# A change to a kernel

A Trainium2 kernel in raw Bass. Each change is traced through the code before it is run; then its result is given, and at the end why.

## The inputs

The reference program's inputs, by name, type and shape:

~~~text
x: float32 [4, 512, 256]
ctx_1024: float32 [4, 512, 256]
g_xattn: float32 [1]
g_ffn: float32 [1]
L0_xattn_Wq: float32 [256, 256]
L0_xattn_bq: float32 [256]
L0_xattn_Wk: float32 [256, 256]
L0_xattn_bk: float32 [256]
L0_xattn_Wv: float32 [256, 256]
L0_xattn_bv: float32 [256]
L0_xattn_Wo: float32 [256, 256]
L0_xattn_bo: float32 [256]
L0_ffn_w_router: float32 [256, 8]
L0_ffn_fc1_w: float32 [8, 256, 512]
L0_ffn_fc2_w: float32 [8, 256, 256]
L0_ffn_gate_w: float32 [256, 512]
L0_ffn_up_w: float32 [256, 512]
L0_ffn_down_w: float32 [512, 256]
~~~

## The kernel

This version passes the check below. Parts that the changes do not touch are left out, as marked.

~~~python
from contextlib import ExitStack
import concourse.bass as bass
from concourse import mybir
P = 128
ALU = mybir.AluOpType
ACT = mybir.ActivationFunctionType
AX = mybir.AxisListType
F32 = mybir.dt.float32
BF16 = mybir.dt.bfloat16
U32 = mybir.dt.uint32
I32 = mybir.dt.int32
def flamingo_layer(nc, x, ctxT, g_xattn, g_ffn, WqT, bq, WkT, bk, WvT, bv, WoT, bo,
                   w_router, fc1_w, fc2_w, gate_w, up_w, down_w, out):
    B, S, D = x.shape
    H = 16
    DK = D // H
    T = B * S
    NT = T // P
    TB = S // P
    DC = D // P
    E = fc1_w.shape[0]
    I2 = fc1_w.shape[2]
    IE = I2 // 2
    ISH = gate_w.shape[1]
    IC = ISH // P
    G = 4
    NG = H // G
    GROUPS = B * NG
# ... lines 29 to 33 left out
    VW = 2 * DK
    VS = DK + 1
    VROW = (H - 1) * VS + VW
# ... lines 37 to 48 left out
    with ExitStack() as stack:
        def sb(name, shape, dt=F32):
            return stack.enter_context(nc.sbuf_tensor(name, shape, dt))
        def sem(name):
            return stack.enter_context(nc.semaphore(name))
        def sems(name, n):
            return [sem(f"{name}{i}") for i in range(n)]
        ident = sb("ident", [P, P])
        before = sb("before", [P, P])
        less = sb("less", [P, 2, P], BF16)
        ones = sb("ones", [P, P])
        W = {n: sb(f"w_{n}", [P, DC, D]) for n in "qkvo"}
        wr = sb("wr", [P, DC, E])
        wgate = sb("wgate", [P, DC, ISH])
        wup = sb("wup", [P, DC, ISH])
        wdown = sb("wdown", [P, IC, D])
        fc2 = sb("fc2", [P, IE // P, E, D])
        bias_qk = sb("bias_qk", [P, 2, DC])
# ... lines 67 to 72 stand in the diff
        CH = sb("CH", [P, NT, D])
        ZERO = sb("ZERO", [P, D])
        stats = sb("stats", [P, NT, 6])
        mv = sb("mv", [P, NT, 2])
        var_eps = sb("var_eps", [P, NT])
        rstd = sb("rstd", [P, NT])
        minus_half = sb("minus_half", [P, NT])
        R1 = sb("R1", [P, 8192])
        R2 = sb("R2", [P, 8192])
        R3 = sb("R3", [P, 8192])
        R4 = sb("R4", [P, NT * VROW + 1024])
        PS = stack.enter_context(nc.psum_tensor("PS", [P, 8, 512], F32))
        fc1 = R3[:, :].rearrange("p (c e n) -> p c e n", c=DC, e=E)
        XN = R2[:, 0:2048].rearrange("p (s t d) -> p s t d", s=2, t=TB)
        XNT = R2[:, 2048:4096].rearrange("p (s c n) -> p s c n", s=2, c=DC)
        CT = R2[:, 4096:6144].rearrange("p (s c n) -> p s c n", s=2, c=DC)
        QP = R3[:, 5120:8192].bitcast(BF16).rearrange("p (j a n) -> p j a n", j=4, a=3)
        QS = [R1[:, 1024 * g:1024 * (g + 1)].bitcast(BF16).rearrange("p (h n) -> p h n", h=G) for g in range(NG)]
        KST = [R1[:, 4096 + 1024 * g:4096 + 1024 * (g + 1)].bitcast(BF16).rearrange("p (h n) -> p h n", h=G)
               for g in range(NG)]
        PT = R2[:, :].rearrange("p (k h n) -> p k h n", k=TB, h=G)
        VA = R4[:, 0:NT * VROW].rearrange("p (t w) -> p t w", t=NT)
        OT = [R4[:, NT * VROW + 512 * i:NT * VROW + 512 * (i + 1)] for i in range(2)]
# ... lines 96 to 105 stand in the diff
        XG = R4[:, 0:768].rearrange("p (s d) -> p s d", s=UN)
        XGT = R4[:, 768:1536].rearrange("p (s d) -> p s d", s=UN)
        HE = R4[:, 1536:2304].rearrange("p (s d) -> p s d", s=UN)
        HET = R4[:, 2304:3072].rearrange("p (s d) -> p s d", s=UN)
        SE = R2[:, 5120:5888].rearrange("p (s d) -> p s d", s=UN)
        YE = R2[:, 5888:6656].rearrange("p (s d) -> p s d", s=UN)
# ... lines 112 to 121 left out
        ecap = sb("ecap", [P, E])
        OH = sb("OH", [P, NT, 2, E])
        OHS = sb("OHS", [P, NT, E])
        PRE = sb("PRE", [P, NT + 1, E])
        RK = sb("RK", [P, TB, E])
# ... lines 127 to 140 left out
        pad = sb("pad", [1, E], I32)
        sc = sb("sc", [P, 4, NT])
        scg = sb("scg", [P, 2, NT])
        w_in = {n: sem(f"w_in_{n}") for n in ("q", "k", "v", "o", "router", "shared", "fc1", "fc2", "bias", "small")}
        x_in = sems("x_in", B)
        ct_in = sems("ct_in", 2)
        const_ready, consts = sem("const_ready"), sem("consts")
        scaled = sem("scaled")
        ln_stats, ln_mv, ln_ve, ln_rstd = sem("ln_stats"), sem("ln_mv"), sem("ln_ve"), sem("ln_rstd")
        xn_ready, xt_done, xnt_ready = sem("xn_ready"), sem("xt_done"), sem("xnt_ready")
        qk_done, v_done = sem("qk_done"), sem("v_done")
        less_ready = sem("less_ready")
        q1_ready, q2_ready, q3_ready = (sem(n) for n in ("q1_ready", "q2_ready", "q3_ready"))
        less1_done, less2_done = sem("less1_done"), sem("less2_done")
        qp_out = sems("qp_out", 4)
        va_ready = sem("va_ready")
        va_ones = sem("va_ones")
        ld_group = sems("ld_group", NG)
        kones = sem("kones")
        smax_done, max_ready = sem("smax_done"), sem("max_ready")
        mt_done, m1_ready, m2_ready = sem("mt_done"), sem("m1_ready"), sem("m2_ready")
# ... lines 162 to 169 stand in the diff
        zero_ready, zero_out, padded, scattered = sem("zero_ready"), sem("zero_out"), sem("padded"), sem("scattered")
        gu_done, silu_ready, hs_ready, down_done, base_ready = (sem(n) for n in ("gu_done", "silu_ready", "hs_ready", "down_done", "base_ready"))
        xg_in = sems("xg_in", UN)
        xg_t, xgt_ready, h1_done, se_ready, he_ready, he1 = (sem(n) for n in ("xg_t", "xgt_ready", "h1_done", "se_ready", "he_ready", "he1"))
        he_t, het_ready, y_done, y_ready = (sem(n) for n in ("he_t", "het_ready", "y_done", "y_ready"))
        y_out = sems("y_out", UN)
        ga_in = sems("ga_in", 2 * NGA)
        fo1, fo_ready = sem("fo1"), sem("fo_ready")
        fo_out = sems("fo_out", NGA)
# ... lines 179 to 190 left out
                step(PASSES - 1, u, False, True)
        EARLY = 4 * G
        def smax_schedule(i, kt):
            s = 4 * i + 6 + kt
            return s if s < GROUPS * G else None
        OUT_AT = TB + 1
# ... lines 197 to 203 stand in the diff
            if n < 6:
                return 7
            return (4, 5, 7)[(n - 6) % 3] if n < EARLY else 3 + n % 3
        def v_bank(t):
            return 0 if t // 2 else 6
        def early_count(b, j):
            if b < 2:
# ... lines 211 to 221 stand in the diff
            sp.dma_start(W["v"][:, :, :], WvT.rearrange("(c p) n -> p c n", p=P)).then_inc(w_in["v"], 16)
            sp.dma_start(W["k"][:, :, :], WkT.rearrange("(c p) n -> p c n", p=P)).then_inc(w_in["k"], 16)
            sp.dma_start(W["q"][:, :, :], WqT.rearrange("(c p) n -> p c n", p=P)).then_inc(w_in["q"], 16)
            sp.dma_start(CT[:, 1, :, :], ctxT[:, S:2 * S].rearrange("(c p) n -> p c n", p=P)).then_inc(ct_in[1], 16)
            for b in range(2, B):
                sp.dma_start(X[:, b * TB:(b + 1) * TB, :], x[b].rearrange("(t p) d -> p t d", p=P)).then_inc(x_in[b], 16)
            sp.dma_start(W["o"][:, :, :], WoT.rearrange("(c p) n -> p c n", p=P)).then_inc(w_in["o"], 16)
# ... lines 229 to 320 left out
        def _(pool):
# ... lines 322 to 342 left out
            nc.gpsimd.tensor_scalar(less[:, 0, :], ident[:, :], -1.0, None, ALU.mult).then_inc(less_ready, 1)
            nc.gpsimd.tensor_scalar(less[:, 1, :], ident[:, :], -4.0, None, ALU.mult).then_inc(less_ready, 1)
            pool.wait_ge(va_ones, 1)
            for b in range(B):
                pool.wait_ge(ln_ve, b + 1)
                sl = slice(b * TB, (b + 1) * TB)
                nc.gpsimd.tensor_tensor(rstd[:, sl], var_eps[:, sl], minus_half[:, sl], ALU.pow).then_inc(ln_rstd, 1)
# ... lines 350 to 352 left out
            pool.wait_ge(kones, NG)
            def rstd_second(b):
                pool.wait_ge(ln_ve, B + b + 1)
                sl = slice(b * TB, (b + 1) * TB)
                nc.gpsimd.tensor_tensor(rstd[:, sl], var_eps[:, sl], minus_half[:, sl], ALU.pow).then_inc(ln_rstd, 1)
            def scatter(b):
                pool.wait_ge(placed, b + 1)
                for t in range(b * TB, (b + 1) * TB):
# ... lines 361 to 366 stand in the diff
            rstd_second(B - 1)
            for b in range(1, B):
                scatter(b)
            pool.wait_ge(pos_y_ready, 1)
            for u in range(UN):
                pool.wait_ge(y_out[u], 16 * (SLOTS // UN))
# ... lines 373 to 380 left out
        def _(act):
            act.dma_start(X[:, 0:TB, :], x[0].rearrange("(t p) d -> p t d", p=P)).then_inc(x_in[0], 16)
            for t_, src in ((bias_qk[:, 0, :], bq), (bias_qk[:, 1, :], bk), (bv_row[:, :], bv.partition_broadcast(P))):
                act.dma_start(t_, src).then_inc(w_in["bias"], 16)
# ... lines 385 to 425 left out
            act.wait_ge(w_in["small"], 48)
            nc.scalar.activation(tg[:, :], gates[:, :], ACT.Tanh).then_inc(scaled, 1)
            def m_first(i):
                act.wait_ge(mt_done, i + 1)
                if i >= 2:
                    act.wait_ge(m_in[i % 2], 32 * (i // 2))
                nc.scalar.copy(mparts[:, i % 2, 0, :], PS[0:G * TB, 7, 0:P]).then_inc(m1_ready, 1)
            def out_copy(i):
                act.wait_ge(pv_done, TB * (i + 1))
# ... lines 435 to 440 stand in the diff
                for kt in range(TB):
                    for j in range(G):
                        act.wait_ge(st_done, G * (TB * i + kt) + j + 1)
# ... lines 444 to 478 stand in the diff
                if b == 1:
                    act.wait_ge(gap_ready, 1)
                    nc.scalar.activation(sc[:, 1, :], sc[:, 0, :], ACT.Exp).then_inc(exp_sc, 1)
            act.wait_ge(xg_t, 1)
            nc.scalar.copy(XGT[:, 0, :], PS[:, 0, 0:D]).then_inc(xgt_ready, 1)
            def hidden_copy(j, u):
                act.wait_ge(he_t, j + 1)
                nc.scalar.copy(HET[:, u, :], PS[:, 4, 0:IE]).then_inc(het_ready, 1)
            def slot_acts(it, u, first, last):
# ... lines 488 to 490 left out
                nc.scalar.activation(SE[:, u, :], PS[:, 1 + u, 0:IE], ACT.Silu).then_inc(se_ready, 1)
                if not (last and u == UN - 1):
                    act.wait_ge(xg_t, j + 2)
                    nc.scalar.copy(XGT[:, (u + 1) % UN, :], PS[:, 0, 0:D]).then_inc(xgt_ready, 1)
# ... lines 495 to 502 left out
        def _(dve):
            def layernorm(b, n0):
                sl = slice(b * TB, (b + 1) * TB)
# ... lines 506 to 512 left out
            def normalise(b, n0, dst, ready):
                dve.wait_ge(ln_rstd, n0 + b + 1)
                for t in range(TB):
                    tt = b * TB + t
                    nc.vector.tensor_scalar(dst(t), X[:, tt, :], mv[:, tt, 0:1], rstd[:, tt:tt + 1],
                                            ALU.subtract, ALU.mult).then_inc(ready, 1)
            def one_max(n):
                s, qt = divmod(n, TB)
                i, j = divmod(s, G)
                dve.wait_ge(smax_done, n + 1)
                if n % 16 == 0 and i >= 2:
                    dve.wait_ge(mt_done, i - 1)
                nc.vector.tensor_reduce(nmax[:, i % 2, j * TB + qt:j * TB + qt + 1], PS[:, smax_bank(n), :], AX.X,
                                        ALU.max, negate=True).then_inc(max_ready, 1)
# ... lines 527 to 571 left out
            def m_second(i):
                dve.wait_ge(m1_ready, i + 1)
                nc.vector.tensor_tensor(mparts[:, i % 2, 1, :], PS[0:G * TB, 7, 0:P], mparts[:, i % 2, 0, :],
                                        ALU.subtract).then_inc(m2_ready, 1)
            def denominators(i):
                dve.wait_ge(ot_t, i + 1)
                if i >= 2:
                    dve.wait_ge(ctx_ready, i - 1)
                o = PS[:, 7, :].rearrange("p (q h w) -> p q h w", q=TB, h=G)
                nc.vector.reciprocal(rden[:, i % 2, :, :], o[:, :, :, DK]).then_inc(rden_ready, 1)
            def head_out(i):
                b, g = divmod(i, NG)
                dve.wait_ge(rden_ready, i + 1)
                o = PS[:, 7, :].rearrange("p (q h w) -> p q h w", q=TB, h=G)
                nc.vector.tensor_tensor(
                    CH[:, b * TB:(b + 1) * TB, g * G * DK:(g + 1) * G * DK].rearrange("p q (h w) -> p q h w", h=G),
                    o[:, :, :, 0:DK], rden[:, i % 2, :, :].unsqueeze(3).to_broadcast([P, TB, G, DK]),
# ... lines 589 to 654 stand in the diff
                tt = slice(b * TB + 2 * h, b * TB + 2 * h + 2)
                nc.vector.scalar_tensor_tensor(out=X[:, tt, :], in0=PS[:, 6 + h, :].rearrange("p (t d) -> p t d", t=2),
                                               scalar=tg[:, 1:2], in1=X[:, tt, :], op0=ALU.mult, op1=ALU.add)\
                    .then_inc(base_ready, 1)
            chain = [0]
            def step(ins):
                chain[0] += 1
                ins.then_inc(dve_route, 1)
                dve.wait_ge(dve_route, chain[0])
# ... lines 664 to 668 left out
            def choose(b):
                tiles = range(b * TB, (b + 1) * TB)
                sl = slice(b * TB, (b + 1) * TB)
                dve.wait_ge(lg_ready, b + 1)
                many(nc.vector.max(mx8[:, t, :], LG[:, t, :]) for t in tiles)
                many(nc.vector.max_index(ix8[:, t, :], mx8[:, t, :], LG[:, t, :]) for t in tiles)
                step(nc.vector.tensor_copy(ixf[:, sl, :], ix8[:, sl, 0:2]))
                step(nc.vector.tensor_tensor(OH[:, sl, :, :], io8[:, :].unsqueeze(1).unsqueeze(1).to_broadcast([P, TB, 2, E]),
                                             ixf[:, sl, :].unsqueeze(3).to_broadcast([P, TB, 2, E]), ALU.is_equal))
                step(nc.vector.tensor_tensor(OHS[:, sl, :], OH[:, sl, 0, :], OH[:, sl, 1, :], ALU.add))
                for t in tiles:
                    ins = nc.vector.tensor_tensor(PRE[:, t + 1, :], PRE[:, t, :], OHS[:, t, :], ALU.add)
                    if t == tiles[-1]:
                        ins.then_inc(chosen, 1)
                        dve.wait_ge(chosen, b + 1)
                    else:
                        step(ins)
# ... lines 686 to 692 stand in the diff
                step(nc.vector.tensor_reduce(posf[:, sl, :], PM[:, sl, :, :], AX.X, ALU.add))
                nc.vector.tensor_copy(pos[:, sl, :], posf[:, sl, :]).then_inc(placed, 1)
# ... lines 695 to 704 stand in the diff
                    to = n + 1
                    many([nc.vector.tensor_copy(tl[:, to, 0:d], tl[:, src, 0:d]),
                          nc.vector.tensor_tensor(tl[:, to, d:E], tl[:, src, d:E], tl[:, src, 0:E - d], ALU.add)])
                    src = to
                many([nc.vector.tensor_scalar(hop[:, :], tl[0:1, 0, :], -float(P), float(CAP), ALU.mult, ALU.add),
                      nc.vector.tensor_tensor(ge[:, 0, :, :], io40[0:1, :].unsqueeze(2).to_broadcast([1, SLOTS, E]),
# ... lines 711 to 715 left out
                nc.vector.scalar_tensor_tensor(out=row[:, :], in0=io40[0:1, :], scalar=float(P), in1=rowf[:, :],
                                               op0=ALU.mult, op1=ALU.add).then_inc(table_ready, 1)
                nc.vector.tensor_scalar(eid[:, :], eidf[:, :], float(E - 1), None, ALU.min).then_inc(table_ready, 1)
            def place_results():
                step(nc.vector.tensor_tensor(shift[:, 0, :], tl[:, 3, :], tl[:, 0, :], ALU.subtract))
                step(nc.vector.scalar_tensor_tensor(out=shift[:, 1, :], in0=shift[:, 0, :], scalar=float(P), in1=ecap[:, :],
                                                    op0=ALU.mult, op1=ALU.subtract))
                step(nc.vector.tensor_tensor(PM[:, :, :, :].rearrange("p t k e -> p (t k) e"), OH[:, :, :, :].rearrange("p t k e -> p (t k) e"),
# ... lines 724 to 756 stand in the diff
            for h in range(2):
                shared_out(0, h)
            for b in range(1, BE):
                for c in range(1 if b == 1 else 0, IC):
                    hidden(b, c)
                for h in range(2):
# ... lines 763 to 769 left out
            def slot_result(it, u):
                dve.wait_ge(y_done, it * UN + u + 1)
                wait(dve, y_out[u], it * 16)
                nc.vector.tensor_copy(YE[:, u, :], PS[:, 5 + u, 0:D]).then_inc(y_ready, 1)
# ... lines 774 to 811 left out
        def _(pe):
            mm = nc.tensor.matmul
            pe.wait_ge(consts, 3)
            def rows_transpose(b):
                for c in range(DC):
# ... lines 817 to 820 left out
                    for t in range(TB):
                        last = nc.tensor.transpose(PS[:, c, t * P:(t + 1) * P], XN[:, b % 2, t, c * P:(c + 1) * P], ident[:, :])
                    last.then_inc(xt_done, 1)
            def scores_for_max(n):
                s, qt = divmod(n, TB)
# ... lines 826 to 856 left out
            for b in range(B):
# ... lines 858 to 860 left out
                for t in range(TB):
# ... lines 862 to 864 left out
                    for c in range(DC):
                        last = mm(PS[:, v_bank(t), (t % 2) * D:(t % 2 + 1) * D], CT[:, s, c, t * P:(t + 1) * P],
# ... lines 867 to 875 left out
                for j in range(4):
# ... lines 877 to 888 left out
                    for c in range(DC):
                        last = mm(PS[:, qk_bank(b, j), :], w[:, c, (j % 2) * P:(j % 2 + 1) * P], src[:, s, c, :],
# ... lines 891 to 900 left out
            def max_transpose(i):
# ... lines 902 to 904 left out
                if i >= 2:
                    pe.wait_ge(ctx_ready, i - 1)
                nc.tensor.transpose(PS[0:G * TB, 7, 0:P], nmax[:, i % 2, :], ident[:, :]).then_inc(mt_done, 1)
            def values(i, kt):
                b, g = divmod(i, NG)
                pe.wait_ge(exp_done, G * (TB * i + kt + 1))
                if kt == 0 and i:
                    pe.wait_ge(ot_ready, i)
                if kt == 0 and i == 0:
                    pe.wait_ge(va_ready, TB * B)
                for j in range(G):
                    last = mm(PS[32 * j:32 * j + VW, 6, :], VA[:, b * TB + kt, (g * G + j) * VS:(g * G + j) * VS + VW], PT[:, kt, j, :],
                              start=(kt == 0), stop=(kt == TB - 1), tile_position=(0, 32 * j))
                last.then_inc(pv_done, 1)
            def out_transpose(i):
                pe.wait_ge(ot_ready, i + 1)
                pe.wait_ge(m2_ready, min(i + 2, GROUPS))
                wait(pe, ctx_ready, i)
# ... lines 923 to 950 stand in the diff
            pe.wait_ge(q3_ready, 4 * B)
            for i in range(GROUPS):
                b, g = divmod(i, NG)
                pe.wait_ge(m_in[i % 2], 32 * (i // 2 + 1))
                if i < NG:
                    pe.wait_ge(kones, g + 1)
                def scores(kt, j):
                    n = G * (TB * i + kt) + j
                    if n >= 3:
                        pe.wait_ge(exp_done, n - 2)
                    mm(PS[:, n % 3, :], KST[g][0:KM, j, kt * P:(kt + 1) * P], QS[g][0:KM, j, :],
                       start=True, stop=True).then_inc(st_done, 1)
                for kt in range(TB):
# ... lines 964 to 974 left out
                        values(i - 1, TB - 1)
                    if kt == 1 and i:
                        out_transpose(i - 1)
                    mx[2]()
                    if kt == 2 and i + 1 < GROUPS:
# ... lines 980 to 1027 stand in the diff
                    for c in range(IC):
                        last = mm(PS[:, 6 + t // 2, (t % 2) * D:(t % 2 + 1) * D], HS[:, b % 2, c, t * P:(t + 1) * P],
# ... lines 1030 to 1077 stand in the diff
            pe.wait_ge(table_ready, 3)
            expert1 = [pe.alloc_register(f"expert1_{u}") for u in range(UN)]
            expert2 = [pe.alloc_register(f"expert2_{u}") for u in range(UN)]
            def expert_of(register):
                return bass.ds(pe.snap(register, min_val=0, max_val=E - 1), 1)
            def transpose_rows(it, u):
                pe.wait_ge(xg_in[u], (it + 1) * 16)
                wait(pe, xgt_ready, it * UN + u)
                for c in range(DC):
                    last = nc.tensor.transpose(PS[:, 0, c * P:(c + 1) * P], XG[:, u, c * P:(c + 1) * P], ident[:, :])
                last.then_inc(xg_t, 1)
            def transpose_hidden(j, u):
                pe.wait_ge(he_ready, j + 1)
                wait(pe, het_ready, j)
                for c in range(IE // P):
                    last = nc.tensor.transpose(PS[:, 4, c * P:(c + 1) * P], HE[:, u, c * P:(c + 1) * P], ident[:, :])
                last.then_inc(he_t, 1)
            def second_product(j, u):
# ... lines 1096 to 1098 left out
                for c in range(IE // P):
                    last = mm(PS[:, 5 + u, 0:D], HET[:, u, c * P:(c + 1) * P], fc2[:, c, e, :],
# ... lines 1101 to 1142 left out
def kernel(**inputs):
# ... lines 1144 to 1147 left out
    B, S, D = a['x'].shape
# ... lines 1149 to 1167 left out
~~~

## The check

Each version is built for the chip and then run in the instruction-level simulator with its race detector on. The run must end, and the outputs must be finite and agree with the reference within bounds. A version can fail by a data race, a semaphore race, a deadlock, NaN or inf, wrong values, a read of memory that it has not written, or a refusal by the build. The simulator fills memory that was never written with NaN and refuses most reads of bytes that still belong to an earlier tile. The race detector takes semaphore waits and drains, with what follows from them, as order. Queue order serves between TensorE's matmuls and transposes, except in the row-tile case below; on another engine it does not order a compute instruction's write after an earlier compute instruction's read, whatever the distance. It also counts as data races, when nothing orders them, two engines on one PSUM bank and 32-partition quadrant, reads included; two matmuls from different row tiles of one tiling mode into one bank and quadrant; and two Pool instructions in which different Q7 cores both read or both write the same 16 partitions, the cores being counted from each operand's start partition. A wait on an engine's compute instruction covers its earlier compute instructions. Most reads of SBUF or PSUM bytes last written under another tensor's name are refused, padding included.

## Change 1, to the kernel above

~~~diff
--- before.py
+++ after.py
@@ -67,6 +67,7 @@
         bias_sc = sb("bias_sc", [P, 2, DC])
         bv_row = sb("bv_row", [P, D])
         bo_row = sb("bo_row", [P, D])
+        tg_bo = sb("tg_bo", [P, D])
         gates = sb("gates", [P, 2])
         tg = sb("tg", [P, 2])
         X = sb("X", [P, NT, D])
@@ -96,10 +97,7 @@
         nmax = sb("nmax", [P, 2, G * TB])
         mparts = sb("mparts", [G * TB, 2, 2, P], BF16)
         rden = sb("rden", [P, 2, TB, G])
-        CTT = R2[:, 0:2048].rearrange("p (s c n) -> p s c n", s=2, c=DC)
-        AO = R2[:, 2048:4096].rearrange("p (s n) -> p s n", s=4)
-        CTT0 = R1[:, 5120:6144].rearrange("p (c n) -> p c n", c=DC)
-        AO0 = R1[:, 4096:5120].rearrange("p (s n) -> p s n", s=2)
+        CTT = R4[:, 0:2048].rearrange("p (s c n) -> p s c n", s=2, c=DC)
         H2T = R1[:, 0:4096].rearrange("p (c n) -> p c n", c=DC)
         SG = R2[:, 4096:5120].rearrange("p (s n) -> p s n", s=2)
         HS = R1[:, 4096:8192].rearrange("p (s c n) -> p s c n", s=2, c=IC)
@@ -162,8 +160,10 @@
         m_in = sems("m_in", 2)
         st_done, exp_done, pv_done, ot_ready = sem("st_done"), sem("exp_done"), sem("pv_done"), sem("ot_ready")
         ot_t, rden_ready, ctx_ready = sem("ot_t"), sem("rden_ready"), sem("ctx_ready")
-        ct_t, ctt_ready, wo_done, ao_ready, x1_ready = (sem(n) for n in ("ct_t", "ctt_ready", "wo_done", "ao_ready", "x1_ready"))
-        h2_ready, h2_t, h2t_ready, lg_done, lg_ready = (sem(n) for n in ("h2_ready", "h2_t", "h2t_ready", "lg_done", "lg_ready"))
+        ct_t, wo_done, x1_ready = (sem(n) for n in ("ct_t", "wo_done", "x1_ready"))
+        ctt_ready, h2t_ready = sems("ctt_ready", DC), sems("h2t_ready", DC)
+        tg_bo_ready, x_biased = sem("tg_bo_ready"), sem("x_biased")
+        h2_ready, h2_t, lg_done, lg_ready = (sem(n) for n in ("h2_ready", "h2_t", "lg_done", "lg_ready"))
         dve_route, chosen, ranked, placed = sem("dve_route"), sem("chosen"), sem("ranked"), sem("placed")
         counted, table_ready, gap_ready, exp_sc = sem("counted"), sem("table_ready"), sem("gap_ready"), sem("exp_sc")
         pos_y_ready = sem("pos_y_ready")
@@ -197,7 +197,19 @@
         M2_AT = 2 * TB + 2
         BE = B - 2
         COMBINED = ((0, 1, 2, 2), (2, 2, 2, 0))
-        AHEAD = 2
+        TAIL = TB * GROUPS - 6
+        USERS = [("ctx_t", 0, 0), ("ctx_t", 0, 1), ("wo", 0, 0), ("wo", 0, 1), ("ctx_t", 1, 0), ("ctx_t", 1, 1),
+                 ("wo", 1, 0), ("wo", 1, 1), ("h2_t", 0, 0), ("h2_t", 0, 1), ("ctx_t", 2, 0), ("ctx_t", 2, 1),
+                 ("router", 0, 0), ("wo", 2, 0), ("wo", 2, 1), ("h2_t", 1, 0), ("h2_t", 1, 1), ("rank", 0, 0),
+                 ("router", 1, 0), ("ctx_t", 3, 0), ("ctx_t", 3, 1), ("h2_t", 2, 0), ("h2_t", 2, 1),
+                 ("wo", 3, 0), ("wo", 3, 1), ("router", 2, 0), ("rank", 1, 0), ("rank", 2, 0),
+                 ("h2_t", 3, 0), ("h2_t", 3, 1), ("router", 3, 0), ("rank", 3, 0), ("count", 0, 0)]
+        def bank(kind, b, part=0):
+            return 3 + USERS.index((kind, b, part)) % 3
+        def gu_bank(n, k):
+            if n % 2 == 0:
+                return k
+            return (2, 6)[k] if n < IC else 2 + k
         def qk_bank(b, j):
             return 2 + j if b < B - 1 or j < 2 else j - 2
         def smax_bank(n):
@@ -211,11 +223,7 @@
                 return 0
             return 1 if b == 2 else 2
         def ctt(b, c):
-            return CTT[:, b % 2, c, :] if b else CTT0[:, c, :]
-        def ctt_bank(b, c):
-            return c if b else 4 + c
-        def wo_bank(b, h):
-            return 2 + h if b else 4 + h
+            return CTT[:, b % 2, c, :]
         @block.sync
         def _(sp):
             sp.dma_start(CT[:, 0, :, :], ctxT[:, 0:S].rearrange("(c p) n -> p c n", p=P)).then_inc(ct_in[0], 16)
@@ -361,6 +369,10 @@
                     for k in range(2):
                         nc.gpsimd.indirect_dma_start(slot_x, bass.IndirectOffsetOnAxis(ap=pos[:, t, k:k + 1], axis=0),
                                                      CH[:, t, :], None).then_inc(scattered, 16)
+            pool.wait_ge(xn_ready, NT)
+            pool.wait_ge(tg_bo_ready, 1)
+            for t in range(NT):
+                nc.gpsimd.tensor_tensor(X[:, t, :], X[:, t, :], tg_bo[:, :], ALU.add).then_inc(x_biased, 1)
             for b in range(B - 1):
                 rstd_second(b)
             scatter(0)
@@ -435,6 +447,14 @@
                 if i >= 2:
                     act.wait_ge(ot_t, i - 1)
                 nc.scalar.copy(OT[i % 2], PS[:, 6, :]).then_inc(ot_ready, 1)
+            def ctt_first(b):
+                act.wait_ge(ct_t, 2 * b + 1)
+                if b >= 2:
+                    act.wait_ge(wo_done, 2 * (b - 1))
+                nc.scalar.copy(ctt(b, 0), PS[:, bank("ctx_t", b, 0), :]).then_inc(ctt_ready[0], 1)
+            def h2t_first(b):
+                act.wait_ge(h2_t, 2 * b + 1)
+                nc.scalar.copy(H2T[:, 0, b * S:(b + 1) * S], PS[:, bank("h2_t", b, 0), :]).then_inc(h2t_ready[0], 1)
             for i in range(GROUPS):
                 if i == 0:
                     m_first(0)
@@ -444,35 +464,32 @@
                         if i:
                             act.wait_ge(pv_done, TB * (i - 1) + kt + 1)
                         nc.scalar.activation(PT[:, kt, j, :], PS[:, (G * (TB * i + kt) + j) % 3, :], ACT.Exp).then_inc(exp_done, 1)
+                        n = TB * i + kt - TAIL
+                        if j == 0 and n in (1, 3):
+                            ctt_first(n // 2)
+                        if j == 0 and n == 5:
+                            h2t_first(0)
+                        if j == 1 and n == 5:
+                            ctt_first(2)
                         if j == 2 and kt == 0 and i:
                             out_copy(i - 1)
                         if j == 2 and kt == 2 and i + 1 < GROUPS:
                             m_first(i + 1)
             out_copy(GROUPS - 1)
-            def ctt_first(b):
-                act.wait_ge(ct_t, 2 * b + 1)
-                if b >= 2:
-                    act.wait_ge(wo_done, 2 * (b - 1))
-                nc.scalar.copy(CTT[:, b % 2, 0, :], PS[:, 0, :]).then_inc(ctt_ready, 1)
-            def h2t_first(b):
-                act.wait_ge(h2_t, 2 * b + 1)
-                nc.scalar.copy(H2T[:, 0, b * S:(b + 1) * S], PS[:, 4, :]).then_inc(h2t_ready, 1)
             def silu(b, c):
                 n = IC * b + c
                 act.wait_ge(gu_done, n + 1)
                 if n >= 2:
                     act.wait_ge(hs_ready, n - 1)
-                nc.scalar.activation(SG[:, n % 2, :], PS[:, 2 * (n % 2), :], ACT.Silu).then_inc(silu_ready, 1)
-            for b in range(B):
-                if b:
-                    h2t_first(b - 1)
-                if b + 1 < B:
-                    ctt_first(b + 1)
-            for c in range(AHEAD):
-                silu(0, c)
-            h2t_first(B - 1)
-            for c in range(AHEAD, IC):
-                silu(0, c)
+                nc.scalar.activation(SG[:, n % 2, :], PS[:, gu_bank(n, 0), :], ACT.Silu).then_inc(silu_ready, 1)
+            h2t_first(1)
+            ctt_first(3)
+            silu(0, 0)
+            h2t_first(2)
+            silu(0, 1)
+            silu(0, 2)
+            h2t_first(3)
+            silu(0, 3)
             for b in range(1, BE):
                 for c in range(IC):
                     silu(b, c)
@@ -589,66 +606,37 @@
                     ALU.mult).then_inc(ctx_ready, 1)
             dve.wait_ge(w_in["small"], 48)
             dve.wait_ge(scaled, 3)
+            nc.vector.tensor_scalar(tg_bo[:, :], bo_row[:, :], tg[:, 0:1], None, ALU.mult).then_inc(tg_bo_ready, 1)
             def ctt_second(b):
                 dve.wait_ge(ct_t, 2 * b + 2)
                 if b >= 2:
                     dve.wait_ge(wo_done, 2 * (b - 1))
-                for c in range(DC) if b == 0 else (1,):
-                    nc.vector.tensor_copy(ctt(b, c), PS[:, ctt_bank(b, c), :]).then_inc(ctt_ready, 1)
-            def ao(n):
-                return AO[:, n % 4, :] if n >= 2 else AO0[:, n, :]
+                nc.vector.tensor_copy(ctt(b, 1), PS[:, bank("ctx_t", b, 1), :]).then_inc(ctt_ready[1], 1)
             def residual(b):
+                dve.wait_ge(x_biased, TB * (b + 1))
                 for h in range(2):
-                    n = 2 * b + h
-                    dve.wait_ge(wo_done, n + 1)
-                    if n >= 4:
-                        dve.wait_ge(x1_ready, n - 3)
+                    dve.wait_ge(wo_done, 2 * b + h + 1)
                     tt = slice(b * TB + 2 * h, b * TB + 2 * h + 2)
-                    nc.vector.tensor_tensor(ao(n).rearrange("p (t d) -> p t d", t=2),
-                                            PS[:, wo_bank(b, h), :].rearrange("p (t d) -> p t d", t=2),
-                                            bo_row[:, :].unsqueeze(1).to_broadcast([P, 2, D]), ALU.add).then_inc(ao_ready, 1)
-                    dve.wait_ge(ao_ready, n + 1)
-                    nc.vector.scalar_tensor_tensor(out=X[:, tt, :], in0=ao(n).rearrange("p (t d) -> p t d", t=2),
+                    nc.vector.scalar_tensor_tensor(out=X[:, tt, :], in0=PS[:, bank("wo", b, h), :].rearrange("p (t d) -> p t d", t=2),
                                                    scalar=tg[:, 0:1], in1=X[:, tt, :], op0=ALU.mult, op1=ALU.add)\
                         .then_inc(x1_ready, 1)
             def statistics(b):
                 dve.wait_ge(x1_ready, 2 * b + 2)
                 layernorm(b, B)
-            m_second(0)
-            for n in range(EARLY, 6 * TB):
-                one_max(n)
-            for i in range(GROUPS):
-                for kt in range(TB):
-                    s = smax_schedule(i, kt)
-                    for qt in range(TB):
-                        if s is not None:
-                            one_max(TB * s + qt)
-                        if i:
-                            n = TB * kt + qt - OUT_AT
-                            if n == 0:
-                                denominators(i - 1)
-                            elif n == 1:
-                                head_out(i - 1)
-                        if TB * kt + qt == M2_AT and i + 1 < GROUPS:
-                            m_second(i + 1)
-            ctt_second(0)
-            residual(0)
-            statistics(0)
-            denominators(GROUPS - 1)
-            head_out(GROUPS - 1)
             def h2t_second(b):
                 dve.wait_ge(h2_t, 2 * b + 2)
-                nc.vector.tensor_copy(H2T[:, 1, b * S:(b + 1) * S], PS[:, 5, :]).then_inc(h2t_ready, 1)
+                dve.wait_ge(st_done, G * TB * (GROUPS - 1 + b // 2))
+                nc.vector.tensor_copy(H2T[:, 1, b * S:(b + 1) * S], PS[:, bank("h2_t", b, 1), :]).then_inc(h2t_ready[1], 1)
             def logits(b):
                 dve.wait_ge(lg_done, b + 1)
                 nc.vector.tensor_copy(LG[:, b * TB:(b + 1) * TB, :],
-                                      PS[:, 6, 0:TB * E].rearrange("p (t e) -> p t e", t=TB)).then_inc(lg_ready, 1)
+                                      PS[:, bank("router", b), 0:TB * E].rearrange("p (t e) -> p t e", t=TB)).then_inc(lg_ready, 1)
             def hidden(b, c):
                 n = IC * b + c
                 dve.wait_ge(silu_ready, n + 1)
                 if b >= 2:
                     dve.wait_ge(down_done, 2 * (b - 1))
-                nc.vector.tensor_tensor(HS[:, b % 2, c, :], SG[:, n % 2, :], PS[:, 2 * (n % 2) + 1, :], ALU.mult)\
+                nc.vector.tensor_tensor(HS[:, b % 2, c, :], SG[:, n % 2, :], PS[:, gu_bank(n, 1), :], ALU.mult)\
                     .then_inc(hs_ready, 1)
             def shared_out(b, h):
                 dve.wait_ge(down_done, 2 * b + h + 1)
@@ -686,7 +674,7 @@
             def place(b):
                 sl = slice(b * TB, (b + 1) * TB)
                 dve.wait_ge(ranked, b + 1)
-                step(nc.vector.tensor_tensor(RK[:, :, :], PS[:, 7, b * TB * E:(b + 1) * TB * E].rearrange("p (t e) -> p t e", t=TB),
+                step(nc.vector.tensor_tensor(RK[:, :, :], PS[:, bank("rank", b), 0:TB * E].rearrange("p (t e) -> p t e", t=TB),
                                              ecap[:, :].unsqueeze(1).to_broadcast([P, TB, E]), ALU.add))
                 step(nc.vector.tensor_tensor(PM[:, sl, :, :], OH[:, sl, :, :],
                                              RK[:, :, :].unsqueeze(2).to_broadcast([P, TB, 2, E]), ALU.mult))
@@ -695,10 +683,10 @@
                 dve.wait_ge(placed, b + 1)
             def tabulate():
                 dve.wait_ge(counted, 1)
-                total = PS[:, 7, NT * E:(NT + 1) * E]
+                total = PS[:, bank("count", 0), 0:E]
                 step(nc.vector.tensor_tensor(cnt_gt[:, :, :], total.unsqueeze(2).to_broadcast([P, E, NT]),
                                              io16[:, :].unsqueeze(1).to_broadcast([P, E, NT]), ALU.is_gt))
-                nc.vector.tensor_tensor(pad[:, :], PS[0:1, 7, NT * E:(NT + 1) * E], ecap[0:1, :], ALU.add).then_inc(table_ready, 1)
+                nc.vector.tensor_tensor(pad[:, :], PS[0:1, bank("count", 0), 0:E], ecap[0:1, :], ALU.add).then_inc(table_ready, 1)
                 step(nc.vector.tensor_reduce(tl[:, 0, :], cnt_gt[:, :, :], AX.X, ALU.add))
                 src = 0
                 for n, d in enumerate((1, 2, 4)):
@@ -724,33 +712,73 @@
                                              shift[:, 1, :].unsqueeze(1).to_broadcast([P, 2 * NT, E]), ALU.mult))
                 step(nc.vector.tensor_reduce(back[:, :, :], PM[:, :, :, :], AX.X, ALU.add))
                 nc.vector.tensor_tensor(pos_y[:, :, :], posf[:, :, :], back[:, :, :], ALU.add).then_inc(pos_y_ready, 1)
+            def tail(n):
+                if n == 0:
+                    ctt_second(0)
+                if n == 1:
+                    residual(0)
+                    statistics(0)
+                if n == 2:
+                    ctt_second(1)
+                    normalised(0)
+                if n == 3:
+                    residual(1)
+                    statistics(1)
+                if n == 4:
+                    h2t_second(0)
+                    ctt_second(2)
+                    normalised(1)
+                if n == 5:
+                    logits(0)
+                    choose(0)
+                    residual(2)
+                    statistics(2)
+            def normalised(b):
+                normalise(b, B, lambda t: CH[:, b * TB + t, :], h2_ready)
             dve.wait_ge(consts, 9)
-            for b in range(B):
-                if b:
-                    residual(b)
-                    h2t_second(b - 1)
-                if b + 1 < B:
-                    ctt_second(b + 1)
-                if b:
-                    statistics(b)
-                if b:
-                    logits(b - 1)
-                normalise(b, B, lambda t: CH[:, b * TB + t, :], h2_ready)
-                if b:
-                    choose(b - 1)
-                if b >= 2:
-                    place(b - 2)
-            for c in range(AHEAD):
-                hidden(0, c)
-            h2t_second(B - 1)
-            place(B - 2)
-            hidden(0, AHEAD)
-            logits(B - 1)
-            choose(B - 1)
+            m_second(0)
+            for n in range(EARLY, 6 * TB):
+                one_max(n)
+            for i in range(GROUPS):
+                for kt in range(TB):
+                    s = smax_schedule(i, kt)
+                    for qt in range(TB):
+                        if s is not None:
+                            one_max(TB * s + qt)
+                        if i:
+                            n = TB * kt + qt - OUT_AT
+                            if n == 0:
+                                denominators(i - 1)
+                            elif n == 1:
+                                head_out(i - 1)
+                        if TB * kt + qt == M2_AT and i + 1 < GROUPS:
+                            m_second(i + 1)
+                    tail(TB * i + kt - TAIL)
+            h2t_second(1)
+            place(0)
+            denominators(GROUPS - 1)
+            head_out(GROUPS - 1)
+            normalised(2)
+            logits(1)
+            choose(1)
+            ctt_second(3)
+            h2t_second(2)
+            hidden(0, 0)
+            residual(3)
+            statistics(3)
+            logits(2)
+            place(1)
+            choose(2)
+            hidden(0, 1)
+            place(2)
+            normalised(3)
+            h2t_second(3)
+            hidden(0, 2)
+            logits(3)
+            choose(3)
             nc.vector.tensor_tensor(sc[:, 0, :], mx8[:, :, 1], mx8[:, :, 0], ALU.subtract).then_inc(gap_ready, 1)
-            for c in range(AHEAD + 1, IC):
-                hidden(0, c)
-            place(B - 1)
+            hidden(0, 3)
+            place(3)
             tabulate()
             hidden(1, 0)
             place_results()
@@ -923,28 +951,83 @@
                 for qt in range(TB):
                     last = nc.tensor.transpose(PS[:, 7, qt * P:(qt + 1) * P], OT[i % 2][:, qt * P:(qt + 1) * P], ident[:, :])
                 last.then_inc(ot_t, 1)
+            def bank_free(kind, b, part=0):
+                n = USERS.index((kind, b, part))
+                if n < 3:
+                    pe.wait_ge(max_ready, G * TB * GROUPS)
+                    return
+                kind, b, part = USERS[n - 3]
+                if kind == "ctx_t":
+                    pe.wait_ge(ctt_ready[part], b + 1)
+                if kind == "wo":
+                    pe.wait_ge(x1_ready, 2 * b + part + 1)
+                if kind == "h2_t":
+                    pe.wait_ge(h2t_ready[part], b + 1)
+                if kind == "router":
+                    pe.wait_ge(lg_ready, b + 1)
+                if kind == "rank":
+                    pe.wait_ge(placed, b + 1)
             def ctx_transpose(b):
+                pe.wait_ge(ctx_ready, NG * (b + 1))
                 for c in range(DC):
-                    pe.wait_ge(ctx_ready, NG * (b + 1))
-                    if b == 0:
-                        pe.wait_ge(max_ready, G * TB * GROUPS)
-                    else:
-                        pe.wait_ge(exp_done, G * TB * GROUPS)
-                        pe.wait_ge(ctt_ready, 2 * b)
+                    bank_free("ctx_t", b, c)
                     for t in range(TB):
-                        last = nc.tensor.transpose(PS[:, ctt_bank(b, c), t * P:(t + 1) * P], CH[:, b * TB + t, c * P:(c + 1) * P], ident[:, :])
+                        last = nc.tensor.transpose(PS[:, bank("ctx_t", b, c), t * P:(t + 1) * P],
+                                                   CH[:, b * TB + t, c * P:(c + 1) * P], ident[:, :])
                     last.then_inc(ct_t, 1)
             def out_projection(b):
                 pe.wait_ge(w_in["o"], 16)
-                pe.wait_ge(ctt_ready, 2 * (b + 1))
+                for c in range(DC):
+                    pe.wait_ge(ctt_ready[c], b + 1)
+                for h in range(2):
+                    bank_free("wo", b, h)
+                    for t in range(2):
+                        for c in range(DC):
+                            last = mm(PS[:, bank("wo", b, h), t * D:(t + 1) * D],
+                                      ctt(b, c)[:, (2 * h + t) * P:(2 * h + t + 1) * P],
+                                      W["o"][:, c, :], start=(c == 0), stop=(c == DC - 1))
+                    last.then_inc(wo_done, 1)
+            def h2_transpose(b):
+                pe.wait_ge(h2_ready, TB * (b + 1))
+                for c in range(DC):
+                    bank_free("h2_t", b, c)
+                    for t in range(TB):
+                        last = nc.tensor.transpose(PS[:, bank("h2_t", b, c), t * P:(t + 1) * P],
+                                                   CH[:, b * TB + t, c * P:(c + 1) * P], ident[:, :])
+                    last.then_inc(h2_t, 1)
+            def router(b):
+                pe.wait_ge(w_in["router"], 16)
+                for c in range(DC):
+                    pe.wait_ge(h2t_ready[c], b + 1)
+                bank_free("router", b)
                 for t in range(TB):
-                    if b:
-                        pe.wait_ge(ao_ready, 2 * (b - 1) + t // 2 + 1)
                     for c in range(DC):
-                        last = mm(PS[:, wo_bank(b, t // 2), (t % 2) * D:(t % 2 + 1) * D], ctt(b, c)[:, t * P:(t + 1) * P],
-                                  W["o"][:, c, :], start=(c == 0), stop=(c == DC - 1))
-                    if t % 2:
-                        last.then_inc(wo_done, 1)
+                        last = mm(PS[:, bank("router", b), t * E:(t + 1) * E], H2T[:, c, b * S + t * P:b * S + (t + 1) * P], wr[:, c, :],
+                                  start=(c == 0), stop=(c == DC - 1))
+                last.then_inc(lg_done, 1)
+            def rank(b):
+                sl = slice(b * TB, (b + 1) * TB)
+                at = PS[:, bank("rank", b), 0:TB * E]
+                pe.wait_ge(chosen, b + 1)
+                bank_free("rank", b)
+                mm(at, before[:, :], OHS[:, sl, :].rearrange("p t e -> p (t e)"), start=True, stop=False)
+                mm(at, ones[:, :], PRE[:, sl, :].rearrange("p t e -> p (t e)"), start=False, stop=True).then_inc(ranked, 1)
+            def tail(n):
+                if n == 0:
+                    ctx_transpose(0)
+                if n == 1:
+                    out_projection(0)
+                if n == 2:
+                    ctx_transpose(1)
+                if n == 3:
+                    out_projection(1)
+                if n == 4:
+                    h2_transpose(0)
+                    ctx_transpose(2)
+                if n == 5:
+                    router(0)
+                    out_projection(2)
+            pe.wait_ge(consts, 9)
             max_transpose(0)
             for n in range(EARLY, 6 * TB):
                 scores_for_max(n)
@@ -980,48 +1063,34 @@
                         max_transpose(i + 1)
                     scores(kt, 3)
                     mx[3]()
-                    if i == GROUPS - 1 and kt == 1:
-                        ctx_transpose(0)
-                    if i == GROUPS - 1 and kt == 3:
-                        out_projection(0)
+                    tail(TB * i + kt - TAIL)
             values(GROUPS - 1, TB - 1)
+            h2_transpose(1)
+            rank(0)
             out_transpose(GROUPS - 1)
-            def h2_transpose(b):
-                for c in range(DC):
-                    pe.wait_ge(h2_ready, TB * (b + 1))
-                    pe.wait_ge(ao_ready, 2)
-                    if b:
-                        pe.wait_ge(h2t_ready, 2 * b)
-                    for t in range(TB):
-                        last = nc.tensor.transpose(PS[:, 4 + c, t * P:(t + 1) * P], CH[:, b * TB + t, c * P:(c + 1) * P], ident[:, :])
-                    last.then_inc(h2_t, 1)
-            def router(b):
-                pe.wait_ge(w_in["router"], 16)
-                pe.wait_ge(h2t_ready, 2 * (b + 1))
-                if b:
-                    pe.wait_ge(lg_ready, b)
-                for t in range(TB):
-                    for c in range(DC):
-                        last = mm(PS[:, 6, t * E:(t + 1) * E], H2T[:, c, b * S + t * P:b * S + (t + 1) * P], wr[:, c, :],
-                                  start=(c == 0), stop=(c == DC - 1))
-                last.then_inc(lg_done, 1)
+            router(1)
             def gate_up(b, c):
                 n = IC * b + c
                 if n == 0:
                     pe.wait_ge(w_in["shared"], 48)
-                    pe.wait_ge(ctt_ready, 2 * B)
-                    pe.wait_ge(ao_ready, 2 * B)
+                    pe.wait_ge(exp_done, G * TB * GROUPS)
+                if n == 1:
+                    pe.wait_ge(ot_ready, GROUPS)
+                if n == IC + 1:
+                    pe.wait_ge(lg_ready, B)
+                if c == 0:
+                    for d in range(DC):
+                        pe.wait_ge(h2t_ready[d], b + 1)
                 if n >= 2:
                     pe.wait_ge(hs_ready, n - 1)
                 for k, w in enumerate((wgate, wup)):
                     for d in range(DC):
-                        last = mm(PS[:, 2 * (n % 2) + k, :], w[:, d, c * P:(c + 1) * P], H2T[:, d, b * S:(b + 1) * S],
+                        last = mm(PS[:, gu_bank(n, k), :], w[:, d, c * P:(c + 1) * P], H2T[:, d, b * S:(b + 1) * S],
                                   start=(d == 0), stop=(d == DC - 1))
                 last.then_inc(gu_done, 1)
             def down(b):
                 pe.wait_ge(hs_ready, IC * (b + 1))
-                pe.wait_ge(lg_ready, B)
-                pe.wait_ge(table_ready, 3)
+                pe.wait_ge(ctx_ready, GROUPS)
                 for t in range(TB):
                     if b:
                         pe.wait_ge(base_ready, 2 * (b - 1) + t // 2 + 1)
@@ -1030,48 +1099,32 @@
                                   wdown[:, c, :], start=(c == 0), stop=(c == IC - 1))
                     if t % 2:
                         last.then_inc(down_done, 1)
-            def rank(b):
-                sl = slice(b * TB, (b + 1) * TB)
-                at = PS[:, 7, b * TB * E:(b + 1) * TB * E]
-                pe.wait_ge(ctx_ready, GROUPS)
-                pe.wait_ge(chosen, b + 1)
-                if b:
-                    pe.wait_ge(placed, b)
-                mm(at, before[:, :], OHS[:, sl, :].rearrange("p t e -> p (t e)"), start=True, stop=False)
-                mm(at, ones[:, :], PRE[:, sl, :].rearrange("p t e -> p (t e)"), start=False, stop=True).then_inc(ranked, 1)
             def count():
                 pe.wait_ge(placed, B)
-                mm(PS[:, 7, NT * E:(NT + 1) * E], ones[:, :], PRE[:, NT, :], start=True, stop=True).then_inc(counted, 1)
-            pe.wait_ge(consts, 9)
-            for b in range(B):
-                if b:
-                    out_projection(b)
-                    h2_transpose(b - 1)
-                if b + 1 < B:
-                    ctx_transpose(b + 1)
-                if b == B - 1:
-                    gate_up(0, 0)
-                if b:
-                    router(b - 1)
-                if b >= 2:
-                    rank(b - 2)
-            for c in range(1, AHEAD):
-                gate_up(0, c)
-            h2_transpose(B - 1)
-            rank(B - 2)
-            gate_up(0, AHEAD)
-            router(B - 1)
-            for c in range(AHEAD + 1, IC):
-                gate_up(0, c)
-            rank(B - 1)
+                bank_free("count", 0)
+                mm(PS[:, bank("count", 0), 0:E], ones[:, :], PRE[:, NT, :], start=True, stop=True).then_inc(counted, 1)
+            gate_up(0, 0)
+            ctx_transpose(3)
+            h2_transpose(2)
+            gate_up(0, 1)
+            out_projection(3)
+            router(2)
+            rank(1)
+            gate_up(0, 2)
+            rank(2)
+            h2_transpose(3)
+            gate_up(0, 3)
+            router(3)
             gate_up(1, 0)
+            rank(3)
+            down(0)
             count()
             for b in range(1, BE):
                 if b > 1:
                     gate_up(b, 0)
                 for c in range(1, IC):
                     gate_up(b, c)
-                    if c == 1:
+                    if c == 1 and b > 1:
                         down(b - 1)
             pe.wait_ge(w_in["fc1"], 16 * DC * E // 2)
             pe.wait_ge(w_in["fc2"], 16 * (IE // P) * E // 2)
~~~

### Trace

1. The diff, hunk by hunk:
 - adds `tg_bo` [P, D] and moves `CTT` to `R4[:, 0:2048]`; drops `AO`, `AO0`, `CTT0`.
 - splits `ctt_ready` and `h2t_ready` into one semaphore per part, adds `tg_bo_ready` and `x_biased`, drops `ao_ready`.
 - adds `TAIL`, `USERS`, `bank()` (PSUM banks 3 to 5 in turn) and `gu_bank` (0,1 / 2,6 / 2,3).
 - Pool adds `tg_bo` into `X`, one instruction per tile.
 - ACT runs `ctt_first` and `h2t_first` inside the last group slots and reorders the silus.
 - DVE computes `tg_bo`, uses a one-instruction residual, moves rank and count reads to `bank(...)`, adds `tail(n)` and a new final order.
 - PE gets `bank_free`, `tail(n)`, a new order, changed `gate_up` and `down` waits, and one bank per rank.

2. Sizes. `CTT` has 2048 columns over 2·DC·512, so DC=2 and D=256; S=512, TB=4. `USERS` runs b from 0 to 3, so B=4. G=4, NG=4, GROUPS=16. Slot q = TB*i+kt runs 0 to 63, and TAIL = 64-6 = 58. `tail(0)` is slot 58 (i=14, kt=2) and `tail(5)` is slot 63 (i=15, kt=3).

3. `CTT` over `VA`. VROW = 15·17+32 = 287, so 2048 columns cover `VA` tiles 0 to 7, batches 0 and 1, last read by group 7's `values`. The first `CTT` write waits `ct_t`, incremented on PE long after those reads. `OT` starts at 4592, clear of it. The tensor name stays R4. `XG` to `HET` overlap it too; their gather lines are left out. `table_ready` comes after `counted`, which PE issues after `out_projection(3)`. No fault is visible there.

4. Pool bias. Who else touches X? `pool.wait_ge(xn_ready, NT)` waits for all 16 first-pass normalisations. `residual(b)` waits `x_biased` 4(b+1). `tg_bo` is written by DVE after `scaled` 3 and Pool waits `tg_bo_ready`. All operands start at partition 0 and lie in SBUF, so each Q7 core stays on its own partitions. The sum X + tg·bo + tg·PS is the old value. Closed.

5. `H2T` over `QS`. `H2T[:, 1, 0:1024]` lies on QS[2], read by group 14, and `H2T[:, 1, 1024:2048]` on QS[3], read by group 15. `dve.wait_ge(st_done, G * TB * (GROUPS - 1 + b // 2))` gives 240 for b=0,1 and 256 for b=2,3. Part 0 lies on QS[0] and QS[1] (groups 12, 13), already finished when ACT has waited for group 15's scores. Closed by those waits.

6. The hand-over from score maxima to `USERS`. `smax_schedule` ends with s=63 at slot 57. Users 0 to 2 wait `max_ready` 256, all of which DVE can give by slot 57 before its own `tail(0)`. Closed.

7. The tail, by hand, in order on each engine. PE issues the scores of slot q, then `tail(q-58)`. ACT does `exp` for j=0 and then its tail copy.
 - PE `tail(0)`: `ctx_t` 0, users 0 and 1. DVE `tail(0)` copies part 1; ACT copies part 0 at n=1, after exp j=0 of slot 59.
 - PE `tail(1)`: `wo` 0, users 2 and 3. User 3 waits user 0, `ctt_ready[0]` ≥ 1. ACT gives it in slot 59, whose scores PE issued before `tail(1)`. It proceeds.
 - PE `tail(2)`: users 4 and 5 wait `ctt_ready[1]` ≥ 1 and `x1_ready` ≥ 1. DVE `tail(0)` and `tail(1)` give them.
 - PE `tail(3)`: users 6 and 7 wait `x1_ready` ≥ 2 and user 4's `ctt_ready[0]` ≥ 2. ACT does `ctt_first(1)` at n=3, the same slot. It proceeds.

8. PE `tail(4)`, slot 62: `h2_transpose(0)` then `ctx_transpose(2)`.
 - `h2_t` 0,0 is user 8 and waits user 5, `ctt_ready[1]` ≥ 2: given.
 - `h2_t` 0,1 is user 9 and waits user 6, `x1_ready` ≥ 3: given by DVE `tail(3)`.
 - `ctx_t` 2,0 is user 10 and waits user 7, `x1_ready` ≥ 4: given.
 - `ctx_t` 2,1 is user 11 and waits user 8, `("h2_t", 0, 0)`: `pe.wait_ge(h2t_ready[part], b + 1)` is `h2t_ready[0]` ≥ 1.

 Who gives that count? Only `h2t_first` increments `h2t_ready[0]`. Its first call is `if j == 0 and n == 5: h2t_first(0)`, in ACT slot 63. Before it, ACT executes `act.wait_ge(st_done, G * (TB * i + kt) + j + 1)` with 4·63+1 = 253.

9. Can `st_done` reach 253 while PE sits in `tail(4)`? Each score matmul adds 1; score n=252 is `scores(3, 0)` of i=15. PE's loop body for kt=2 ends `scores(kt, 3)`, `mx[3]()`, `tail(TB * i + kt - TAIL)`, so at `tail(4)` exactly 63·4 = 252 scores have been issued. Lines 964 to 974 are left out; could they issue a score of slot 63 early? Such a call would come before the printed `scores(2, 3)`, and ACT would then take its count for that earlier score, breaking ACT's numbered waits and bank order. The printed fourth score of each slot fixes the order. So PE waits for ACT's copy, ACT waits for score 252, and score 252 stands behind PE's wait in the same stream.

10. Does any other engine break the circle? DVE's `tail(4)` begins with `h2t_second(0)`, which increments `h2t_ready[1]`, not part 0. It then sits in `ctt_second(2)` on `ct_t` ≥ 6, which PE's blocked transpose would give. Pool never touches `h2t_ready`. Other schedules do not help, since both blocked streams are in program order.

11. The remaining order, briefly. PE's sequence after the loop follows `USERS` through 32. `gate_up` n=1 waits `ot_ready` 16 before bank 6, n=5 waits `lg_ready` 4 before bank 3, and `down(0)` waits `hs_ready` 4 and `ctx_ready` 16 before banks 6 and 7. `rank` keeps one accumulation group per bank visit, so its start flag, which by the Trainium skill's page on PSUM clears bits over the whole bank and written quadrants, hits no open group. `count` uses bank 5 after `h2t_ready[1]` ≥ 4. No second fault appears here.

12. Weighing. The circle of steps 8 to 10 is met on every schedule in slot 62, before any result leaves, and no race was found before it. The forecast is that the run stops for ever with PE on `h2t_ready[0]`, ACT on `st_done` 253 and DVE on `ct_t` 6.

Verdict before the run: it deadlocks (chance of passing: 4 in 100).

### Result

The version deadlocked.

~~~text
DeadlockException: Deadlock detected!
simulate(): machine quiescent with 38 timeline(s) still parked — deadlock:
  core 0 I-1917: parked on SemWait { wait: SyncWait { sync_type: semaphore, id: 152, ant_name: Some("st_done"), wait_mode: sem_ge_imm, wait_value: Some(253), wait_reg: None }, receive_overhead_ns: 4 }
  core 0 I-2916: parked on SemWait { wait: SyncWait { sync_type: semaphore, id: 159, ant_name: Some("ct_t"), wait_mode: sem_ge_imm, wait_value: Some(6), wait_reg: None }, receive_overhead_ns: 11 }
  core 0 I-399: parked on SemWait { wait: SyncWait { sync_type: semaphore, id: 177, ant_name: Some("table_ready"), wait_mode: sem_ge_imm, wait_value: Some(3), wait_reg: None }, receive_overhead_ns: 0 }
  core 0 I-5277: parked on SemWait { wait: SyncWait { sync_type: semaphore, id: 164, ant_name: Some("h2t_ready0"), wait_mode: sem_ge_imm, wait_value: Some(1), wait_reg: None }, receive_overhead_ns: 29 }
  core 0 I-750: parked on SemWait { wait: SyncWait { syn
~~~

## Trying a fix

Steps 8 to 10 found it: `h2t_ready0` 1 is PE's wait in `tail(4)`, `st_done` 253 ACT's and `ct_t` 6 DVE's; the cut message's `table_ready` 3 is downstream. `h2t_first(0)` must run in slot 62, after its last exponential, before ACT needs score 252.

~~~diff
--- before.py
+++ after.py
@@ -468,5 +468,5 @@
                         if j == 0 and n in (1, 3):
                             ctt_first(n // 2)
-                        if j == 0 and n == 5:
+                        if j == 3 and n == 4:
                             h2t_first(0)
                         if j == 1 and n == 5:
~~~

ACT needs only `st_done` 252 and `h2_t` 1 before the copy; PE gives both before its wait for `h2t_ready[0]`. Groups 12 and 13 have finished with the overwritten `QS` bytes, and bank 5 is handed on through the same semaphore. `ctt_first(2)` still follows `ct_t` 5. Recounting `USERS` through 32 shows no second circle; left-out lines and races after slot 62 remain the risk. Chance of passing: 88 in 100.

The patched version passed the check.

The check now ends and passes, which confirms that the circle is gone and that it hid no second fault that the check sees; the patched version was not run on a chip. The patch cures the fault and keeps the whole change. Its cost is order: ACT waits for `h2_t` before the exponentials of slot 63. Moving `ctx_transpose(2)` to the head of PE's `tail(5)` would also break the circle; no run tested that. So the try's "must run in slot 62, after its last exponential" is too strong: the run shows that this place is enough, not that it is the only one.

## Why change 1 failed

The rule comes from the code: each engine runs its waits in program order, so a wait must not need an instruction that stands behind it in its own stream. Before the change `h2_transpose` and `h2t_first` stood after the group loop, and `ctt_second(0)` copied both parts on DVE. A chip would hang too (not run); the Trainium skill's page on debugging hangs lists an unsatisfiable set of semaphore waits as a cause.

The trace in hindsight. Steps 8 to 10 decided it, and the run bore them out. One detail is false: step 3 lets `XG` to `HET` overlap `CTT`, but `HET` starts at column 2304 of `R4`, past the 2048 columns of `CTT`; nothing rested on it. Step 9 met the left-out score lines and closed on the printed `scores(kt, 3)`, which the run agrees with. Steps 3 and 4 rested in part on left-out lines, for the gather into `XG` and for the calls behind `xn_ready`. The patched version keeps those lines and the `USERS` order, so the check raises nothing there. The trace named no second fault.

To carry over. When one engine waits for an instruction of another, here PE for a copy that frees a PSUM bank, check that neither that instruction nor anything before it in its own stream needs, directly or through a third engine, an instruction that stands behind the wait. Here that meant comparing slot and sub-step counts.
